# Startup rework: constants and weights moved to other DMA queues, a PE transpose for the value bias, restaggered chunk preparation, and a PE path for the last probability turn

A Trainium2 kernel in Tile, reviewed for correctness before it was run.

## The reference

~~~python
import numpy as np
import jax
import jax.numpy as jnp
def _softmax(x, axis=-1):
    return jax.nn.softmax(x, axis=axis)
def _gelu(x):
    return jax.nn.gelu(x, approximate=True)
def _silu(x):
    return jax.nn.silu(x)
def _sigmoid(x):
    return jax.nn.sigmoid(x)
def _layernorm(x, axis=-1, eps=1e-05):
    m = jnp.mean(x, axis=axis, keepdims=True)
    v = jnp.var(x, axis=axis, keepdims=True)
    return (x - m) / jnp.sqrt(v + eps)
def _scatter_add(tgt, idx, src, axis=0):
    return tgt.at[idx].add(src)
def _segment_sum(src, seg, n):
    return jax.ops.segment_sum(src, seg, n)
kernel_name = 'mk_prb_d1_jaxref_r4_4aa810'
def setup_inputs(seed: int=0):
    np.random.seed(seed)
    _w = jnp.asarray
    def _L0_attn_setup():
        import jax, jax.numpy as jnp
        import numpy as np
        B, S, HID = (1, 1024, 512)
        NH, D = (16, 128)
        RATIO, TOPK, WIN = (4, 8, 128)
        ROPE_DIM = D // 2
        EPS = 1e-06
        NEG = -1e+30
        def rmsnorm(x, w):
            return x * jax.lax.rsqrt(jnp.mean(x * x, axis=-1, keepdims=True) + EPS) * w
        def apply_rope(x, pos):
            half = ROPE_DIM // 2
            inv = 1.0 / 10000.0 ** (jnp.arange(half, dtype=x.dtype) * (2.0 / ROPE_DIM))
            ang = pos.astype(x.dtype)[:, None] * inv[None, :]
            cos, sin = (jnp.cos(ang), jnp.sin(ang))
            x1, x2, rest = (x[..., :half], x[..., half:ROPE_DIM], x[..., ROPE_DIM:])
            return jnp.concatenate([x1 * cos - x2 * sin, x1 * sin + x2 * cos, rest], axis=-1)
        key = jax.random.key(seed)
        ks = jax.random.split(key, 16)
        n = jax.random.normal
        s = 0.02
        return {'hidden_states': n(ks[0], (B, S, HID), jnp.float32), 'Wq': n(ks[1], (HID, NH * D)) * s, 'bq': jnp.zeros((NH * D,)), 'Wcmp': n(ks[2], (HID, 1)) * s, 'bcmp': jnp.zeros((1,)), 'Wk': n(ks[3], (HID, D)) * s, 'bk': jnp.zeros((D,)), 'Wv': n(ks[4], (HID, D)) * s, 'bv': jnp.zeros((D,)), 'Wlk': n(ks[5], (HID, NH * D)) * s, 'blk': jnp.zeros((NH * D,)), 'Wlv': n(ks[6], (HID, NH * D)) * s, 'blv': jnp.zeros((NH * D,)), 'qn_w': jnp.ones((D,)), 'kn_w': jnp.ones((D,)), 'Wo': n(ks[7], (NH * D, HID)) * s, 'bo': jnp.zeros((HID,))}
    _L0_attn_in = _L0_attn_setup()
    def _L0_ffn_setup():
        import jax, jax.numpy as jnp
        import numpy as np
        FP8 = jnp.float8_e4m3fn
        key = jax.random.key(seed)
        k1, k2 = jax.random.split(key)
        input1 = jax.random.normal(k1, (2, 1024, 512), dtype=jnp.float32)
        input2 = jax.random.normal(k2, (512, 512), dtype=jnp.float32)
        scale = jnp.array(0.5, dtype=jnp.float32)
        scale1 = jnp.array(0.5, dtype=jnp.float32)
        return {'input1': input1, 'input2': input2, 'scale': scale, 'scale1': scale1}
    _L0_ffn_in = _L0_ffn_setup()
    _d = {'L0_attn_hidden_states': _L0_attn_in['hidden_states'], 'L0_attn_Wq': _L0_attn_in['Wq'], 'L0_attn_bq': _L0_attn_in['bq'], 'L0_attn_Wcmp': _L0_attn_in['Wcmp'], 'L0_attn_bcmp': _L0_attn_in['bcmp'], 'L0_attn_Wk': _L0_attn_in['Wk'], 'L0_attn_bk': _L0_attn_in['bk'], 'L0_attn_Wv': _L0_attn_in['Wv'], 'L0_attn_bv': _L0_attn_in['bv'], 'L0_attn_Wlk': _L0_attn_in['Wlk'], 'L0_attn_blk': _L0_attn_in['blk'], 'L0_attn_Wlv': _L0_attn_in['Wlv'], 'L0_attn_blv': _L0_attn_in['blv'], 'L0_attn_qn_w': _L0_attn_in['qn_w'], 'L0_attn_kn_w': _L0_attn_in['kn_w'], 'L0_attn_Wo': _L0_attn_in['Wo'], 'L0_attn_bo': _L0_attn_in['bo'], 'L0_ffn_input2': _L0_ffn_in['input2'], 'L0_ffn_scale': _L0_ffn_in['scale'], 'L0_ffn_scale1': _L0_ffn_in['scale1']}
    _x0 = _d['L0_attn_hidden_states']
    _d['L0_attn_hidden_states'] = jax.random.normal(jax.random.fold_in(jax.random.key(seed), 1), (4, 1024, 512), dtype=_x0.dtype)
    del _x0
    return _d
def reference(L0_attn_hidden_states, L0_attn_Wq, L0_attn_bq, L0_attn_Wcmp, L0_attn_bcmp, L0_attn_Wk, L0_attn_bk, L0_attn_Wv, L0_attn_bv, L0_attn_Wlk, L0_attn_blk, L0_attn_Wlv, L0_attn_blv, L0_attn_qn_w, L0_attn_kn_w, L0_attn_Wo, L0_attn_bo, L0_ffn_input2, L0_ffn_scale, L0_ffn_scale1):
    def _L0_attn_ref(hidden_states, Wq, bq, Wcmp, bcmp, Wk, bk, Wv, bv, Wlk, blk, Wlv, blv, qn_w, kn_w, Wo, bo):
        import jax, jax.numpy as jnp
        import numpy as np
        B, S, HID = (1, 1024, 512)
        NH, D = (16, 128)
        RATIO, TOPK, WIN = (4, 8, 128)
        ROPE_DIM = D // 2
        EPS = 1e-06
        NEG = -1e+30
        def rmsnorm(x, w):
            return x * jax.lax.rsqrt(jnp.mean(x * x, axis=-1, keepdims=True) + EPS) * w
        def apply_rope(x, pos):
            half = ROPE_DIM // 2
            inv = 1.0 / 10000.0 ** (jnp.arange(half, dtype=x.dtype) * (2.0 / ROPE_DIM))
            ang = pos.astype(x.dtype)[:, None] * inv[None, :]
            cos, sin = (jnp.cos(ang), jnp.sin(ang))
            x1, x2, rest = (x[..., :half], x[..., half:ROPE_DIM], x[..., ROPE_DIM:])
            return jnp.concatenate([x1 * cos - x2 * sin, x1 * sin + x2 * cos, rest], axis=-1)
        Bq, Sq, _ = hidden_states.shape
        C = Sq // RATIO
        scale = 1.0 / jnp.sqrt(jnp.float32(D))
        pos = jnp.arange(Sq)
        q = (hidden_states @ Wq + bq).reshape(Bq, Sq, NH, D).transpose(0, 2, 1, 3)
        q = apply_rope(rmsnorm(q, qn_w), pos)
        w_log = (hidden_states @ Wcmp + bcmp).reshape(Bq, C, RATIO)
        w_cmp = jax.nn.softmax(w_log, axis=-1)
        entries = jnp.einsum('bcr,bcrh->bch', w_cmp, hidden_states.reshape(Bq, C, RATIO, HID))
        block_ends = jnp.arange(1, C + 1) * RATIO - 1
        ck = apply_rope(rmsnorm(entries @ Wk + bk, kn_w), block_ends)
        cv = entries @ Wv + bv
        sc = jnp.einsum('bhsd,bcd->bhsc', q, ck) * scale
        causal = block_ends[None, None, None, :] <= pos[None, None, :, None]
        sc = jnp.where(causal, sc, NEG)
        tv, ti = jax.lax.top_k(sc, TOPK)
        sel = (tv > NEG / 2).astype(sc.dtype)
        m = jnp.max(tv, axis=-1, keepdims=True)
        e = jnp.exp(tv - m) * sel
        pw = e / jnp.maximum(e.sum(axis=-1, keepdims=True), 1e-09)
        v_g = cv[jnp.arange(Bq)[:, None, None, None], ti]
        ctx_sparse = jnp.einsum('bhsk,bhskd->bhsd', pw, v_g)
        lk = apply_rope(rmsnorm((hidden_states @ Wlk + blk).reshape(Bq, Sq, NH, D).transpose(0, 2, 1, 3), kn_w), pos)
        lv = (hidden_states @ Wlv + blv).reshape(Bq, Sq, NH, D).transpose(0, 2, 1, 3)
        nc = Sq // WIN
        qc = q.reshape(Bq, NH, nc, WIN, D)
        def windowize(x):
            prev = jnp.pad(x, ((0, 0), (0, 0), (WIN, 0), (0, 0)))[:, :, :-WIN].reshape(Bq, NH, nc, WIN, D)
            cur = x.reshape(Bq, NH, nc, WIN, D)
            return jnp.concatenate([prev, cur], axis=3)
        kw, vw = (windowize(lk), windowize(lv))
        i = jnp.arange(WIN)[:, None]
        j = jnp.arange(2 * WIN)[None, :]
        rel = i + WIN - j
        band = (rel >= 0) & (rel <= WIN)
        kpos_ok = jnp.arange(nc)[:, None, None] * WIN - WIN + j[None] >= 0
        mask = band[None] & kpos_ok
        sl = jnp.einsum('bhcqd,bhckd->bhcqk', qc, kw) * scale
        sl = jnp.where(mask[None, None], sl, NEG)
        pl = jax.nn.softmax(sl, axis=-1)
        ctx_local = jnp.einsum('bhcqk,bhckd->bhcqd', pl, vw).reshape(Bq, NH, Sq, D)
        merged = (ctx_sparse + ctx_local) * 0.5
        out = merged.transpose(0, 2, 1, 3).reshape(Bq, Sq, NH * D) @ Wo + bo
        return out
    def _L0_ffn_ref(input1, input2, scale, scale1):
        import jax, jax.numpy as jnp
        import numpy as np
        FP8 = jnp.float8_e4m3fn
        q1 = (input1 * scale).astype(FP8)
        q2 = (input2 * scale1).astype(FP8)
        d1 = q1.astype(jnp.float32) * (1.0 / scale)
        d2 = q2.astype(jnp.float32) * (1.0 / scale1)
        return jnp.einsum('bmk,kn->bmn', d1, d2)
    x = L0_attn_hidden_states
    xn = _layernorm(x, axis=-1)
    x = x + _L0_attn_ref(xn, L0_attn_Wq, L0_attn_bq, L0_attn_Wcmp, L0_attn_bcmp, L0_attn_Wk, L0_attn_bk, L0_attn_Wv, L0_attn_bv, L0_attn_Wlk, L0_attn_blk, L0_attn_Wlv, L0_attn_blv, L0_attn_qn_w, L0_attn_kn_w, L0_attn_Wo, L0_attn_bo) + _L0_ffn_ref(xn, L0_ffn_input2, L0_ffn_scale, L0_ffn_scale1)
    return x
_drawn_inputs = setup_inputs
def setup_inputs(seed=0):
    import zlib
    import numpy as np
    out = dict(_drawn_inputs(seed))
    spreads = {'L0_attn_bq': (0.0, 0.8),
     'L0_attn_bk': (0.0, 0.8),
     'L0_attn_bv': (0.0, 0.8),
     'L0_attn_blk': (0.0, 0.8),
     'L0_attn_blv': (0.0, 0.8),
     'L0_attn_qn_w': (1.0, 0.6),
     'L0_attn_kn_w': (1.0, 0.6),
     'L0_attn_bo': (0.0, 0.8)}
    factors = {'L0_attn_Wq': 8.0,
     'L0_attn_Wcmp': 8.0,
     'L0_attn_Wk': 8.0,
     'L0_attn_Wv': 8.0,
     'L0_attn_Wlk': 8.0,
     'L0_attn_Wlv': 8.0,
     'L0_attn_Wo': 8.0}
    for name, (base, spread) in spreads.items():
        noise = np.random.default_rng([zlib.crc32(name.encode()), seed]).standard_normal(out[name].shape)
        drawn = base * np.exp(spread * noise) if base else spread * noise
        out[name] = jnp.asarray(drawn.astype(out[name].dtype))
    for name, factor in factors.items():
        out[name] = (out[name] * factor).astype(out[name].dtype)
    return out
~~~

## The kernel before

This version passed the check below.

~~~python
import math
from contextlib import ExitStack
import numpy as np
import concourse.bass as bass
import concourse.tile as tile
from concourse import mybir
from concourse.bass import ds, ts
from concourse.masks import make_identity
from concourse._compat import with_exitstack
F32 = mybir.dt.float32
BF16 = mybir.dt.bfloat16
U32 = mybir.dt.uint32
AF = mybir.ActivationFunctionType
ALU = mybir.AluOpType
AX = mybir.AxisListType
P = 128
D = 128
RATIO = 4
ROPE = 64
HALF = ROPE // 2
BLK = 32
NB = P // BLK
EPS_LN = 1e-5
EPS_RMS = 1e-6
NEG = -1e30
TAKEN = 3e38
TAKEN_FROM = 1e38
FP8_MIN_NORMAL = 2.0**-6
FP8_OVERFLOW = 1.1 * 2.0**119
@with_exitstack
def kernel_body(
    ctx: ExitStack,
    tc: tile.TileContext,
    hidden: bass.AP,
    Wq: bass.AP,
    bq: bass.AP,
    Wcmp: bass.AP,
    bcmp: bass.AP,
    Wk: bass.AP,
    bk: bass.AP,
    Wv: bass.AP,
    bv: bass.AP,
    Wlk: bass.AP,
    blk: bass.AP,
    Wlv: bass.AP,
    blv: bass.AP,
    qn_w: bass.AP,
    kn_w: bass.AP,
    Wo: bass.AP,
    bo: bass.AP,
    input2: bass.AP,
    scale: bass.AP,
    scale1: bass.AP,
    rope: bass.AP,
    rows: bass.AP,
    out: bass.AP,
):
    nc = tc.nc
    B, S, HID = hidden.shape
    NH = Wq.shape[1] // D
    KK = HID // P
    NCH = S // P
    NU = NH // 2
    NE = P // RATIO
    NT = B * NCH
    assert S // RATIO <= 2 * P and NU == 8 and HID == 512
    const = ctx.enter_context(tc.tile_pool(name="const", bufs=1))
    work = ctx.enter_context(tc.tile_pool(name="work", bufs=2))
    dram = ctx.enter_context(tc.tile_pool(name="dram", bufs=2, space=bass.MemoryType.DRAM))
    psum = ctx.enter_context(tc.tile_pool(name="psum", bufs=2, space=bass.MemoryType.PSUM))
    def blocks(v):
        return v.rearrange("p (b i) -> p b i", i=BLK)
    def scratch(name, shape=(P, 512), dtype=F32):
        return work.tile(list(shape), dtype, tag="scratch", name=name, bufs=3)
    def pp(name):
        return psum.tile([P, 512], F32, tag="pp", name=name, bufs=2)
    ctx.enter_context(tc.manual_schedule())
    x_tiles, angles = {}, {}
    def load_x(t):
        b, c = divmod(t, NCH)
        xt = work.tile([P, HID], F32, tag="x", name=f"x_{t}", bufs=3)
        nc.sync.dma_start(xt, hidden[b, ts(c, P), :])
        x_tiles[t] = xt
    def load_angles(t):
        c = t % NCH
        cs = work.tile([P, ROPE], F32, tag="cs", name=f"cs_{t}")
        nc.sync.dma_start(cs, rope[ts(c, P), :])
        cse = work.tile([NE, ROPE], F32, tag="cse", name=f"cse_{t}")
        nc.sync.dma_start(
            cse, rope.rearrange("(n r) f -> n r f", r=RATIO)[ts(c, NE), RATIO - 1, :]
        )
        angles[t] = (cs, cse)
    wqk_sb = [const.tile([P, KK, 512], F32, name=f"wqk_{u}") for u in range(NU)]
    wlv_sb = [const.tile([P, KK, 256], F32, name=f"wlv_{u}") for u in range(NU)]
    wo_sb = [const.tile([P, 2, HID], F32, name=f"wo_{u}") for u in range(NU)]
    def load_wqk(u, engine):
        for i, w in enumerate((Wq, Wlk)):
            engine.dma_start(
                wqk_sb[u][:, :, ts(i, 256)], w[:, ts(u, 256)].rearrange("(k p) n -> p k n", p=P)
            )
    def load_wlv(u, engine):
        engine.dma_start(wlv_sb[u], Wlv[:, ts(u, 256)].rearrange("(k p) n -> p k n", p=P))
    def load_wo(u, engine):
        engine.dma_start(wo_sb[u], Wo[ts(u, 256), :].rearrange("(h p) n -> p h n", p=P))
    load_x(0)
    load_wqk(0, nc.sync)
    load_angles(0)
    load_wlv(0, nc.sync)
    wkv_sb = const.tile([P, KK, 2 * D], F32, name="wkv_sb")
    nc.sync.dma_start(wkv_sb[:, :, 0:D], Wk.rearrange("(k p) n -> p k n", p=P))
    nc.sync.dma_start(wkv_sb[:, :, D : 2 * D], Wv.rearrange("(k p) n -> p k n", p=P))
    load_wqk(1, nc.sync)
    load_x(1)
    load_angles(1)
    load_wlv(1, nc.sync)
    load_wqk(2, nc.sync)
    load_wlv(2, nc.sync)
    bias_f = work.tile([P, 1024], F32, tag="probT", name="bias_f", bufs=1)[0:BLK, 0:512]
    nc.vector.memset(bias_f, 0.0)
    wcmp_sb = const.tile([P, KK], F32, name="wcmp_sb")
    with nc.allow_non_contiguous_dma(reason="512 words once"):
        nc.scalar.dma_start(wcmp_sb, Wcmp.rearrange("(k p) o -> p (k o)", p=P))
    nc.scalar.dma_start(bias_f[0:NU, 0:256], bq.rearrange("(u n) -> u n", u=NU))
    nc.scalar.dma_start(bias_f[0:NU, 256:512], blk.rearrange("(u n) -> u n", u=NU))
    nc.scalar.dma_start(bias_f[NU : NU + 1, 0:D], bk.partition_broadcast(1))
    nc.scalar.dma_start(bias_f[NU : NU + 1, D : 2 * D], bv.partition_broadcast(1))
    norm_w = const.tile([P, 2, D], F32, name="norm_w")
    nc.scalar.dma_start(norm_w[:, 0, :], qn_w.partition_broadcast(P))
    nc.scalar.dma_start(norm_w[:, 1, :], kn_w.partition_broadcast(P))
    bcmp_sb = const.tile([1, 1], F32, name="bcmp_sb")
    nc.scalar.dma_start(bcmp_sb, bcmp.partition_broadcast(1))
    scales = const.tile([P, 2], F32, name="scales")
    nc.scalar.dma_start(scales[:, 0:1], scale.partition_broadcast(P))
    nc.scalar.dma_start(scales[:, 1:2], scale1.partition_broadcast(P))
    nhalf = const.tile([P, 4], F32, name="nhalf")
    nc.vector.memset(nhalf, -0.5)
    ones = const.tile([1, P], F32, name="ones")
    nc.vector.memset(ones, 1.0)
    ident = const.tile([P, P], F32, name="ident")
    make_identity(nc, ident)
    ident_b = const.tile([P, P], BF16, name="ident_b")
    inv = const.tile([P, 1], F32, name="inv")
    bias_b = const.tile([P, 512], BF16, name="bias_b")
    nc.vector.memset(bias_b, 0.0)
    sel = const.tile([P, NU + 1], BF16, name="sel")
    mask_b = const.tile([P, 2 * P + NE], BF16, name="mask_b")
    bo_sb = const.tile([P, HID], F32, name="bo_sb")
    blvT = const.tile([P, NH], F32, name="blvT")
    def small_constants():
        nc.vector.tensor_copy(ident_b, ident)
        nc.vector.tensor_scalar(
            norm_w[:, 0, :], norm_w[:, 0, :], 1.0 / math.sqrt(D), None, ALU.mult
        )
        part = work.tile([P, 1024], F32, tag="probB", name="part", bufs=1).bitcast(BF16)
        part = part[0:BLK, 0:512]
        nc.vector.tensor_copy(bias_b[0:BLK, :], bias_f)
        nc.vector.tensor_tensor(bias_f, bias_f, bias_b[0:BLK, :], ALU.subtract)
        nc.vector.tensor_copy(part, bias_f)
        nc.vector.tensor_copy(bias_b[BLK : 2 * BLK, :], part)
        nc.vector.tensor_tensor(bias_f, bias_f, part, ALU.subtract)
        nc.vector.tensor_copy(bias_b[2 * BLK : 3 * BLK, :], bias_f)
        nc.vector.tensor_tensor(
            sel, ident[:, 0 : NU + 1], ident[:, BLK : BLK + NU + 1], ALU.add
        )
        nc.vector.tensor_tensor(
            sel, sel, ident[:, 2 * BLK : 2 * BLK + NU + 1], ALU.add
        )
    def masks():
        mask_f = scratch("mask_f")
        nc.gpsimd.memset(mask_f[:, 0 : 2 * P + NE], 0.0)
        for cols, step, base, mult in (
            (ds(0, P), 1, 0, -1),
            (ds(P, P), -1, 0, 1),
            (ds(2 * P, NE), -RATIO, 1 - RATIO, 1),
        ):
            n = NE if step == -RATIO else P
            nc.gpsimd.affine_select(
                out=mask_f[:, cols],
                in_=mask_f[:, cols],
                compare_op=ALU.is_ge,
                fill=NEG,
                base=base,
                pattern=[[step, n]],
                channel_multiplier=mult,
            )
        nc.vector.tensor_copy(mask_b, mask_f[:, 0 : 2 * P + NE])
    def late_constants():
        nc.gpsimd.dma_start(bo_sb, bo.partition_broadcast(P))
        with nc.allow_non_contiguous_dma(reason="2048 words once"):
            nc.gpsimd.dma_start(blvT, blv.rearrange("(h d) -> d h", d=D))
        nc.vector.tensor_scalar(blvT, blvT, 0.5, None, ALU.mult)
        nc.vector.tensor_tensor(inv, scales[:, 0:1], scales[:, 1:2], ALU.mult)
        nc.vector.reciprocal(inv, inv)
    def quantize(dst, src, scalar, tag):
        v = scratch(f"qv_{tag}") if tag[0] == "x" else src
        m = scratch(f"qm_{tag}")
        nc.vector.tensor_scalar(v, src, scalar, None, ALU.mult)
        nc.vector.tensor_scalar(
            m.bitcast(U32), v.bitcast(U32), 0x7F800000, None, ALU.bitwise_and
        )
        nc.vector.tensor_scalar(m, m, FP8_MIN_NORMAL, 1.5 * 2.0**20, ALU.max, ALU.mult)
        nc.gpsimd.tensor_tensor(v, v, m, ALU.add)
        yield
        nc.gpsimd.tensor_tensor(v, v, m, ALU.subtract)
        yield
        nc.gpsimd.tensor_scalar(m, v, FP8_OVERFLOW, 0.0, ALU.mult, ALU.mult)
        yield
        nc.gpsimd.tensor_tensor(dst, v, m, ALU.add)
        yield
    w2_sb = const.tile([P, KK, HID], BF16, name="w2_sb")
    def load_w2():
        for k in range(KK):
            w2f = scratch(f"w2f_{k}")
            nc.gpsimd.dma_start(w2f, input2[ts(k, P), :])
            yield from quantize(w2_sb[:, k, :], w2f, scales[:, 1:2], f"w2_{k}")
    def rstd_of(ss, n, mul, eps, name):
        r = work.tile([P, 4], F32, tag="rstd", name=name, bufs=4)
        r = r[: ss.shape[0], 0:n]
        nc.gpsimd.tensor_scalar(r, ss, mul, eps, ALU.mult, ALU.add)
        nc.gpsimd.tensor_tensor(r, r, nhalf[: ss.shape[0], 0:n], ALU.pow)
        return r
    def square_sum(acc, src, name):
        junk = work.tile([P, D], BF16, tag="junk", name=f"junk_{name}", bufs=1)
        nc.scalar.activation(junk[: src.shape[0]], src, AF.Square, accum_out=acc)
    def rotate(th, cs, nh, a, name):
        p = th.shape[0]
        a = a.rearrange("p (h t f) -> p h t f", h=nh, t=2)
        bb = work.tile([P, 4, 2, HALF], F32, tag="ropeb", name=f"rb_{name}", bufs=1)
        bb = bb[:p, 0:nh]
        x12 = th[:, :, 0:ROPE].rearrange("p h (t f) -> p h t f", t=2)
        def wide(v):
            return v.unsqueeze(1).unsqueeze(1).to_broadcast([p, nh, 2, HALF])
        nc.gpsimd.tensor_tensor(bb, x12, wide(cs[:, HALF:ROPE]), ALU.mult)
        nc.vector.tensor_tensor(a, x12, wide(cs[:, 0:HALF]), ALU.mult)
        nc.vector.tensor_tensor(x12[:, :, 0, :], a[:, :, 0, :], bb[:, :, 1, :], ALU.subtract)
        nc.vector.tensor_tensor(x12[:, :, 1, :], a[:, :, 1, :], bb[:, :, 0, :], ALU.add)
    entries = {}
    chunks = {}
    def chunk_prep(t):
        b, c = divmod(t, NCH)
        xt = x_tiles[t]
        if c == 0:
            entries[b] = (
                work.tile([P, 2 * P], F32, tag="ckT", name=f"ckT_{b}"),
                work.tile([P, 2, D], F32, tag="cv", name=f"cv_{b}"),
            )
        ckT, cv = entries[b]
        st = work.tile([P, 8], F32, tag="lnst", name=f"lnst_{t}")
        nc.vector.bn_stats(st[:, 0:6], xt)
        nc.vector.bn_aggr(st[:, 6:8], st[:, 0:6])
        r = rstd_of(st[:, 7:8], 1, 1.0, EPS_LN, f"lnr_{t}")
        yield "A0"
        if c == 0:
            nc.gpsimd.memset(cv, 0.0)
        yield "B0"
        xn = scratch(f"xn_{t}")
        nc.vector.tensor_scalar(xn, xt, st[:, 6:7], r, ALU.subtract, ALU.mult)
        yield "A1"
        xp = pp(f"xp_{t}")
        for k in range(KK):
            nc.tensor.transpose(xp[:, ts(k, P)], xn[:, ts(k, P)], ident)
        yield "B1"
        xnT = work.tile([P, KK, P], F32, tag="xnT", name=f"xnT_{t}")
        nc.scalar.copy(xnT.rearrange("p k s -> p (k s)"), xp)
        chunks[t] = xnT
        yield "A2"
        lp = pp(f"lp_{t}")
        for k in range(KK):
            nc.tensor.matmul(
                lp[0:1, 0:P],
                wcmp_sb[:, k : k + 1],
                xnT[:, k, :],
                start=(k == 0),
                stop=(k == KK - 1),
            )
        yield "B2"
        wlf = work.tile([P, P], F32, tag="few", name=f"wl_{t}", bufs=1)[0:1, :]
        wl = wlf.rearrange("p (n r) -> p n r", r=RATIO)
        red = work.tile([1, 2, NE], F32, tag="red", name=f"red_{t}", bufs=1)
        nc.vector.tensor_scalar(wlf, lp[0:1, 0:P], bcmp_sb[0:1, 0:1], None, ALU.add)
        nc.vector.tensor_reduce(red[:, 0, :], wl, AX.X, ALU.max)
        def over_r(v):
            return v.unsqueeze(2).to_broadcast([1, NE, RATIO])
        nc.vector.tensor_tensor(wl, wl, over_r(red[:, 0, :]), ALU.subtract)
        nc.scalar.activation(wlf, wlf, AF.Exp)
        yield "A3"
        yield "B3"
        nc.vector.tensor_reduce(red[:, 1, :], wl, AX.X, ALU.add)
        nc.vector.reciprocal(red[:, 1, :], red[:, 1, :])
        nc.vector.tensor_tensor(wl, wl, over_r(red[:, 1, :]), ALU.mult)
        yield "A4"
        wp = pp(f"wp_{t}")
        nc.tensor.matmul(wp[:, 0:P], ones, wlf, start=True, stop=True)
        yield "B4"
        prod = scratch(f"prod_{t}", (P, KK, P))
        nc.vector.tensor_tensor(
            prod, xnT, wp[:, 0:P].unsqueeze(1).to_broadcast([P, KK, P]), ALU.mult
        )
        entT = work.tile([P, KK, NE], F32, tag="entT", name=f"entT_{t}", bufs=1)
        nc.vector.tensor_reduce(
            entT.rearrange("p k n -> p (k n)"),
            prod.rearrange("p k (n r) -> p (k n) r", r=RATIO),
            AX.X,
            ALU.add,
        )
        yield "A5"
        ep = pp(f"ep_{t}")
        for k in range(KK):
            nc.tensor.matmul(
                ep[0:NE, 0 : 2 * D],
                entT[:, k, :],
                wkv_sb[:, k, :],
                start=(k == 0),
                stop=False,
            )
        nc.tensor.matmul(
            ep[0:NE, 0 : 2 * D],
            sel[:, NU : NU + 1].to_broadcast([P, NE]),
            bias_b[:, 0 : 2 * D],
            start=False,
            stop=True,
        )
        yield "B5"
        g, o = divmod(c * NE, P)
        nc.scalar.copy(cv[o : o + NE, g, :], ep[0:NE, D : 2 * D])
        ess = work.tile([NE, 1], F32, tag="ess", name=f"ess_{t}", bufs=1)
        square_sum(ess, ep[0:NE, 0:D], f"e{t}")
        er = rstd_of(ess, 1, 1.0 / D, EPS_RMS, f"er_{t}")
        ck = work.tile([NE, 1, D], F32, tag="ck", name=f"ck_{t}", bufs=1)
        nc.scalar.copy(ck[:, 0, :], ep[0:NE, 0:D])
        yield "A6"
        yield "B6"
        nc.vector.scalar_tensor_tensor(
            ck[:, 0, :], ck[:, 0, :], er, norm_w[0:NE, 1, :], ALU.mult, ALU.mult
        )
        ra = work.tile([P, P], F32, tag="few", name=f"ra_e{t}", bufs=1)[0:NE, 0:ROPE]
        rotate(ck, angles[t][1], 1, ra, f"e{t}")
        yield "A7"
        cp = pp(f"cp_{t}")
        nc.tensor.transpose(cp[:, 0:NE], ck[:, 0, :], ident[:NE, :NE])
        yield "B7"
        nc.vector.tensor_copy(ckT[:, ts(c, NE)], cp[:, 0:NE])
        yield "A8"
    def chunk_eight(t):
        xt, xnT = x_tiles[t], chunks[t]
        x8 = work.tile([P, KK * P], BF16, tag="x8", name=f"x8_{t}", bufs=1)
        src = xnT.rearrange("p k s -> p (k s)")
        yield from quantize(x8, src, scales[:, 0:1], f"x_{t}")
        fp = pp(f"fp_{t}")
        for k in range(KK):
            nc.tensor.matmul(
                fp, x8[:, ts(k, P)], w2_sb[:, k, :], start=(k == 0), stop=(k == KK - 1)
            )
        yield
        f = scratch(f"f_{t}")
        nc.vector.scalar_tensor_tensor(f, fp, inv, bo_sb, ALU.mult, ALU.add)
        nc.gpsimd.tensor_tensor(xt, xt, f, ALU.add)
    units = {}
    def place(n):
        return divmod(n, NU)
    def queries(n):
        t, u = place(n)
        xnT = chunks[t]
        qp = psum.tile([P, 512], F32, tag="qp", name=f"qp_{n}")
        for k in range(KK):
            nc.tensor.matmul(qp, xnT[:, k, :], wqk_sb[u][:, k, :], start=(k == 0), stop=False)
        nc.tensor.matmul(
            qp, sel[:, u : u + 1].to_broadcast([P, P]), bias_b, start=False, stop=True
        )
        ss = work.tile([P, 4], F32, tag="ss", name=f"ss_{n}")
        units[n] = {"qp": qp, "ss": ss}
    def squares(n, heads):
        w = units[n]
        for i in heads:
            square_sum(w["ss"][:, i : i + 1], w["qp"][:, ts(i, D)], f"{n}_{i}")
    def spread(n):
        w = units[n]
        w["r"] = rstd_of(w["ss"], 4, 1.0 / D, EPS_RMS, f"r_{n}")
    def normalize(n):
        t, u = place(n)
        w = units[n]
        qp, r = w.pop("qp"), w["r"]
        th = work.tile([P, 4, D], F32, tag="th", name=f"th_{n}", bufs=1)
        for i in range(4):
            nc.vector.scalar_tensor_tensor(
                th[:, i, :],
                qp[:, ts(i, D)],
                r[:, i : i + 1],
                norm_w[:, i // 2, :],
                ALU.mult,
                ALU.mult,
            )
        thb = work.tile([P, NB, 2, 2 * BLK], F32, tag="thb", name=f"thb_{n}", bufs=1)
        spare = thb.rearrange("p b t x -> p (b t x)")[:, 0 : 4 * ROPE]
        rotate(th, angles[t][0], 4, spare, f"{n}")
        w["th"], w["thb"] = th, thb
    def turn_keys(n):
        w = units[n]
        th = w.pop("th").rearrange("p g (b i) -> p b g i", i=BLK)
        thb = w.pop("thb")
        nc.vector.transpose(
            thb[:, :, 0, :].rearrange("p b (i g) -> p b g i", g=2), th[:, :, 0:2, :]
        )
        nc.vector.transpose(
            thb[:, :, 1, :].rearrange("p b (g i) -> p b g i", g=2), th[:, :, 2:4, :]
        )
        turned = dram.tile([NB, NB, BLK, 4 * BLK], F32, tag="qk", name=f"qk_{n}")
        for a in range(NB):
            nc.sync.dma_start(
                turned[a].rearrange("b j x -> j b x"),
                thb[ds(a * BLK, BLK)].rearrange("p b t x -> p b (t x)"),
            )
        w["turned"] = turned
    def fetch_keys(n):
        w = units[n]
        turned = w.pop("turned").rearrange("a b j (t x) -> t (b j) a x", t=2)
        qT = work.tile([P, NB, 2 * BLK], F32, tag="qT", name=f"qT_{n}")
        lkT = work.tile([P, NB, 2 * BLK], F32, tag="lkT", name=f"lkT_{n}", bufs=NU + 2)
        nc.sync.dma_start(qT, turned[0])
        nc.sync.dma_start(lkT, turned[1])
        w["qT"], w["lkT"] = qT.rearrange("p a (i g) -> p (a i) g", g=2), lkT
    def values_of(n):
        t, u = place(n)
        xnT = chunks[t]
        vp = pp(f"vp_{n}")
        for k in range(KK):
            nc.tensor.matmul(
                vp[:, 0:256],
                xnT[:, k, :],
                wlv_sb[u][:, k, :],
                start=(k == 0),
                stop=(k == KK - 1),
            )
        units[n]["vp"] = vp
    def keep_values(n):
        w = units[n]
        lv = work.tile([P, 2, D], F32, tag="lv", name=f"lv_{n}", bufs=NU + 2)
        nc.scalar.copy(lv.rearrange("p h d -> p (h d)"), w.pop("vp")[:, 0:256])
        w["lv"] = lv
    heads = {}
    probs = [work.tile([P, 512], F32, name=f"prob_{h}", bufs=1) for h in range(2)]
    def columns(n):
        t, _ = place(n)
        c = t % NCH
        lo = 0 if c else P
        m = (c + 1) * NE
        return c, m, ds(lo, 2 * P - lo), ds(2 * P, m)
    def scores(n, h):
        t, _ = place(n)
        c, m, loc, spa = columns(n)
        w = units[n]
        qT, lkT = w["qT"], w["lkT"]
        ckT, _ = entries[t // NCH]
        sc = psum.tile([P, 512], F32, tag="sc", name=f"sc_{n}_{h}")
        q = qT[:, :, h]
        nc.tensor.matmul(sc[:, loc], ident_b, mask_b[:, loc], start=True, stop=False)
        if c:
            nc.tensor.matmul(
                blocks(sc[:, 0:P]),
                q,
                units[n - NU]["lkT"][:, :, ds(h * BLK, BLK)],
                start=False,
                stop=False,
            )
        nc.tensor.matmul(
            blocks(sc[:, P : 2 * P]), q, lkT[:, :, ds(h * BLK, BLK)], start=False, stop=True
        )
        nc.tensor.matmul(sc[:, spa], q, ckT[:, 0:m], start=True, stop=False)
        nc.tensor.matmul(
            sc[:, ds(2 * P + m - NE, NE)],
            ident_b,
            mask_b[:, 2 * P : 2 * P + NE],
            start=False,
            stop=True,
        )
        heads[n, h] = {"sc": sc}
    def weigh(n, h):
        c, m, loc, spa = columns(n)
        w = heads[n, h]
        sc = w.pop("sc")
        top = work.tile([P, 8], F32, tag="top", name=f"top_{n}_{h}")
        neg = work.tile([P, 2], F32, tag="neg", name=f"neg_{n}_{h}")
        tot = work.tile([P, 2], F32, tag="tot", name=f"tot_{n}_{h}", bufs=3)
        taken = work.tile([P, 2 * P], BF16, tag="taken", name=f"taken_{n}_{h}")
        prob = probs[h]
        if n % (NU * NCH) == 0:
            nc.gpsimd.memset(prob[:, 2 * P + NE : 4 * P], 0.0)
        nc.vector.reduce_max(neg[:, 0:1], sc[:, loc], AX.X, negate=True)
        nc.vector.max(top, sc[:, spa])
        nc.vector.tensor_scalar(neg[:, 1:2], top[:, 0:1], -1.0, 1e29, ALU.mult, ALU.min)
        nc.vector.match_replace(taken[:, 0:m], top, sc[:, spa], TAKEN)
        nc.scalar.activation(
            prob[:, loc], sc[:, loc], AF.Exp, bias=neg[:, 0:1], accum_out=tot[:, 0:1]
        )
        nc.scalar.activation(prob[:, spa], sc[:, spa], AF.Exp, bias=neg[:, 1:2])
        w.update(tot=tot, taken=taken, prob=prob)
    def settle(n, h):
        c, m, loc, spa = columns(n)
        w = heads[n, h]
        tot, taken, prob = w["tot"], w["taken"], w["prob"]
        nc.vector.scalar_tensor_tensor(
            prob[:, spa],
            taken[:, 0:m],
            TAKEN_FROM,
            prob[:, spa],
            ALU.is_ge,
            ALU.mult,
            accum_out=tot[:, 1:2],
        )
        nc.vector.tensor_scalar(tot, tot, 1e-9, None, ALU.max)
        nc.vector.reciprocal(tot, tot)
        nc.vector.tensor_scalar(prob[:, spa], prob[:, spa], tot[:, 1:2], None, ALU.mult)
    def settle_window(n, h):
        _, _, loc, _ = columns(n)
        prob, tot = heads[n, h]["prob"], heads[n, h]["tot"]
        nc.scalar.mul(prob[:, loc], prob[:, loc], tot[:, 0:1])
    def parts_of(n):
        c, m, _, _ = columns(n)
        return range(0 if c else 1, 3 if m <= P else 4)
    def of_heads(tile_, n):
        g = 2 * len(parts_of(n))
        return tile_[:, 0 : NB * g * BLK].rearrange("p (b g i) -> p b g i", g=g, i=BLK)
    def turn(n):
        parts = parts_of(n)
        g = len(parts)
        pb = work.tile([P, 1024], F32, tag="probB", name=f"probB_{n}", bufs=1)
        pb = of_heads(pb, n)
        for h in range(2):
            prob = heads.pop((n, h))["prob"]
            nc.vector.transpose(
                pb[:, :, ds(h * g, g), :],
                prob[:, parts[0] * P : (parts[-1] + 1) * P].rearrange(
                    "p (g b i) -> p b g i", b=NB, i=BLK
                ),
            )
        turned = dram.tile([P, 1024], F32, tag="pr", name=f"pr_{n}")
        turned = turned[:, 0 : NB * 2 * g * BLK]
        nc.sync.dma_start(turned, pb.rearrange("p b g i -> p (b g i)"))
        units[n]["pr"] = turned
    def fetch(n):
        probT = work.tile([P, 1024], F32, tag="probT", name=f"probT_{n}", bufs=1)
        probT = of_heads(probT, n)
        turned = units[n].pop("pr").rearrange("(a j) (b x) -> b j a x", a=NB, b=NB)
        for b in range(NB):
            nc.sync.dma_start(
                probT[ds(b * BLK, BLK)].rearrange("j a g i -> j a (g i)"), turned[b]
            )
        units[n]["probT"] = probT
    def values(n):
        t, _ = place(n)
        _, cv = entries[t // NCH]
        w, parts = units[n], parts_of(n)
        cp = psum.tile([P, 2, P], F32, tag="ctx", name=f"cp_{n}", bufs=1)
        probT = w.pop("probT")
        for h in range(2):
            for i in parts:
                if i < 2:
                    v = (w if i else units[n - NU])["lv"][:, h, :]
                else:
                    v = cv[:, i - 2, :]
                nc.tensor.matmul(
                    blocks(cp[:, h, :]),
                    v,
                    probT[:, :, h * len(parts) + i - parts[0], :],
                    start=(i == parts[0]),
                    stop=(i == parts[-1]),
                )
        w["cp"] = cp
    def keep_context(n):
        _, u = place(n)
        w = units[n]
        cT = work.tile([P, 2, P], F32, tag="cT", name=f"cT_{n}", bufs=1)
        cp = w.pop("cp")
        for h in range(2):
            nc.scalar.activation(
                cT[:, h, :],
                cp[:, h, :],
                AF.Identity,
                bias=blvT[:, 2 * u + h : 2 * u + h + 1],
                scale=0.5,
            )
        w["cT"] = cT
    outs = {}
    def to_output(n):
        t, u = place(n)
        b, c = divmod(t, NCH)
        if u == 0:
            outs[t] = psum.tile([P, HID], F32, tag="out", name=f"op_{t}", bufs=1)
        op, cT = outs[t], units[n].pop("cT")
        for h in range(2):
            nc.tensor.matmul(
                op,
                cT[:, h, :],
                wo_sb[u][:, h, :],
                start=(u == 0 and h == 0),
                stop=(u == NU - 1 and h == 1),
            )
        if u == NU - 1:
            xt = x_tiles[t]
            nc.vector.tensor_tensor(xt, xt, op, ALU.add)
            nc.sync.dma_start(out[b, ts(c, P), :], xt)
    NN = NT * NU
    running = []
    def steps(n=1):
        for g in running:
            for _ in range(n):
                next(g, None)
    def until(g, step):
        for at in g:
            if at == step:
                break
    def for_unit(n, *todo):
        if 0 <= n < NN:
            for f, *more in todo:
                f(n, *more)
    first, eight_weights = chunk_prep(0), load_w2()
    until(first, "A2")
    small_constants()
    until(first, "B2")
    masks()
    for s in range(-2, NN + 2):
        t, u = place(s)
        if s == -1:
            running = [chunk_prep(1)]
        if u == 6 and 0 <= t and t + 2 < NT:
            running = [*running[-2:], chunk_prep(t + 2)]
        if u == 2 and 0 <= t < NT:
            running = [*running[-2:], chunk_eight(t)]
        if u == 3 and 0 <= t and t + 2 < NT:
            load_x(t + 2)
        for_unit(s, (scores, 0), (scores, 1))
        for_unit(s - 2, (keep_context,))
        for_unit(s, (weigh, 0), (weigh, 1))
        for_unit(s + 2, (queries,))
        for_unit(s, (settle, 0), (settle, 1))
        if s == -2:
            until(first, "A4")
        steps()
        for_unit(s + 2, (squares, (0, 1, 2, 3)), (spread,))
        for_unit(s, (settle_window, 0), (settle_window, 1))
        for_unit(s - 2, (to_output,))
        if s == -2:
            until(first, "A5")
        if s == -1:
            until(first, "A7")
        steps()
        for_unit(s, (turn,))
        for_unit(s + 1, (values_of,))
        for_unit(s + 2, (normalize,))
        for_unit(s - 1, (values,))
        for_unit(s, (fetch,))
        for_unit(s + 2, (turn_keys,), (fetch_keys,))
        for_unit(s + 1, (keep_values,))
        if s == -1:
            until(first, "A8")
        if s < NU:
            if s < 2:
                for _ in range(4):
                    next(eight_weights, None)
            if s == -1:
                late_constants()
            if 3 <= s + 5 < NU:
                load_wqk(s + 5, nc.gpsimd)
            if 3 <= s + 4 < NU:
                load_wlv(s + 4, nc.gpsimd)
            if 0 <= s + 1 < NU:
                load_wo(s + 1, nc.gpsimd)
        if u == 6 and 0 <= t and t + 2 < NT:
            load_angles(t + 2)
        units.pop(s - 1 - NU, None)
_INS = [
    "L0_attn_hidden_states", "L0_attn_Wq", "L0_attn_bq", "L0_attn_Wcmp", "L0_attn_bcmp",
    "L0_attn_Wk", "L0_attn_bk", "L0_attn_Wv", "L0_attn_bv", "L0_attn_Wlk", "L0_attn_blk",
    "L0_attn_Wlv", "L0_attn_blv", "L0_attn_qn_w", "L0_attn_kn_w", "L0_attn_Wo", "L0_attn_bo",
    "L0_ffn_input2", "L0_ffn_scale", "L0_ffn_scale1",
]
_OUTS = [((4, 1024, 512), "float32")]
def _constants(seq):
    freq = np.float32(1.0) / np.float32(10000.0) ** (
        np.arange(HALF, dtype=np.float32) * np.float32(2.0 / ROPE)
    )
    ang = np.arange(seq, dtype=np.float32)[:, None] * freq[None, :]
    rope = np.concatenate([np.cos(ang), np.sin(ang)], axis=1).astype(np.float32)
    r = np.arange(P) % 32
    rows = [(r // 3 == s) for s in range(3)] + [(r % 3 == k) for k in range(3)]
    return {"rope": rope, "rows": np.stack(rows, axis=1).astype(np.float32)}
def kernel(**inputs):
    import concourse.bacc as _bacc
    from concourse.bass_utils import run_bass_kernel_spmd as _run
    nc = _bacc.Bacc("TRN2", target_bir_lowering=False, num_devices=1)
    given = {name: np.ascontiguousarray(inputs[name]).reshape(np.shape(inputs[name]) or (1,)) for name in _INS}
    given.update(_constants(given[_INS[0]].shape[1]))
    arrays, args = {}, []
    for name, a in given.items():
        arrays[f"in_{name}_dram"] = a
        args.append(
            nc.dram_tensor(
                f"in_{name}_dram", a.shape, mybir.dt.from_np(a.dtype), kind="ExternalInput"
            ).ap()
        )
    for i, (shape, dtype) in enumerate(_OUTS):
        dt = mybir.dt.from_np(np.dtype(dtype))
        args.append(nc.dram_tensor(f"out_{i}_dram", shape, dt, kind="ExternalOutput").ap())
    with tile.TileContext(nc) as tc:
        kernel_body(tc, *args)
    r = _run(nc, [arrays], core_ids=[0])
    return r.results[0]["out_0_dram"]
~~~

## The change

The change shortens the start and the tail of the kernel. The strided 2048-word load of `blv` becomes a contiguous `[16, 128]` load that TensorE transposes. The raw `input2` rows are staged in `wo_sb` tiles not yet needed, and the remaining weight loads move from the gpsimd queue to the scalar queue. `chunk_prep` is restaggered so that each PSUM result is written in one half step and read in a later one, and chunk 1 starts one unit earlier. The last unit turns its probabilities with PE transposes instead of a round trip through DRAM.

~~~diff
--- before.py
+++ after.py
@@ -103,15 +103,15 @@
     def load_wo(u, engine):
         engine.dma_start(wo_sb[u], Wo[ts(u, 256), :].rearrange("(h p) n -> p h n", p=P))
     load_x(0)
     load_wqk(0, nc.sync)
+    load_x(1)
     load_angles(0)
     load_wlv(0, nc.sync)
     wkv_sb = const.tile([P, KK, 2 * D], F32, name="wkv_sb")
     nc.sync.dma_start(wkv_sb[:, :, 0:D], Wk.rearrange("(k p) n -> p k n", p=P))
     nc.sync.dma_start(wkv_sb[:, :, D : 2 * D], Wv.rearrange("(k p) n -> p k n", p=P))
     load_wqk(1, nc.sync)
-    load_x(1)
     load_angles(1)
     load_wlv(1, nc.sync)
     load_wqk(2, nc.sync)
     load_wlv(2, nc.sync)
@@ -126,8 +126,10 @@
     nc.scalar.dma_start(bias_f[NU : NU + 1, D : 2 * D], bv.partition_broadcast(1))
     norm_w = const.tile([P, 2, D], F32, name="norm_w")
     nc.scalar.dma_start(norm_w[:, 0, :], qn_w.partition_broadcast(P))
     nc.scalar.dma_start(norm_w[:, 1, :], kn_w.partition_broadcast(P))
+    blv_n = work.tile([P, D], F32, tag="few", name="blv_n", bufs=1)[0:NH, :]
+    nc.scalar.dma_start(blv_n, blv.rearrange("(h d) -> h d", h=NH))
     bcmp_sb = const.tile([1, 1], F32, name="bcmp_sb")
     nc.scalar.dma_start(bcmp_sb, bcmp.partition_broadcast(1))
     scales = const.tile([P, 2], F32, name="scales")
     nc.scalar.dma_start(scales[:, 0:1], scale.partition_broadcast(P))
@@ -146,9 +148,8 @@
     mask_b = const.tile([P, 2 * P + NE], BF16, name="mask_b")
     bo_sb = const.tile([P, HID], F32, name="bo_sb")
     blvT = const.tile([P, NH], F32, name="blvT")
     def small_constants():
-        nc.vector.tensor_copy(ident_b, ident)
         nc.vector.tensor_scalar(
             norm_w[:, 0, :], norm_w[:, 0, :], 1.0 / math.sqrt(D), None, ALU.mult
         )
         part = work.tile([P, 1024], F32, tag="probB", name="part", bufs=1).bitcast(BF16)
@@ -184,14 +185,14 @@
                 channel_multiplier=mult,
             )
         nc.vector.tensor_copy(mask_b, mask_f[:, 0 : 2 * P + NE])
     def late_constants():
-        nc.gpsimd.dma_start(bo_sb, bo.partition_broadcast(P))
-        with nc.allow_non_contiguous_dma(reason="2048 words once"):
-            nc.gpsimd.dma_start(blvT, blv.rearrange("(h d) -> d h", d=D))
-        nc.vector.tensor_scalar(blvT, blvT, 0.5, None, ALU.mult)
+        nc.scalar.dma_start(bo_sb, bo.partition_broadcast(P))
         nc.vector.tensor_tensor(inv, scales[:, 0:1], scales[:, 1:2], ALU.mult)
         nc.vector.reciprocal(inv, inv)
+        bp = pp("blvT_ps")
+        nc.tensor.transpose(bp[:, 0:NH], blv_n, ident[:NH, :NH])
+        nc.scalar.activation(blvT, bp[:, 0:NH], AF.Copy, scale=0.5)
     def quantize(dst, src, scalar, tag):
         v = scratch(f"qv_{tag}") if tag[0] == "x" else src
         m = scratch(f"qm_{tag}")
         nc.vector.tensor_scalar(v, src, scalar, None, ALU.mult)
@@ -207,13 +208,12 @@
         yield
         nc.gpsimd.tensor_tensor(dst, v, m, ALU.add)
         yield
     w2_sb = const.tile([P, KK, HID], BF16, name="w2_sb")
-    def load_w2():
+    w2_raw = [wo_sb[NU // 2 + k][:, 0, :] for k in range(KK)]
+    def round_w2():
         for k in range(KK):
-            w2f = scratch(f"w2f_{k}")
-            nc.gpsimd.dma_start(w2f, input2[ts(k, P), :])
-            yield from quantize(w2_sb[:, k, :], w2f, scales[:, 1:2], f"w2_{k}")
+            yield from quantize(w2_sb[:, k, :], w2_raw[k], scales[:, 1:2], f"w2_{k}")
     def rstd_of(ss, n, mul, eps, name):
         r = work.tile([P, 4], F32, tag="rstd", name=name, bufs=4)
         r = r[: ss.shape[0], 0:n]
         nc.gpsimd.tensor_scalar(r, ss, mul, eps, ALU.mult, ALU.add)
@@ -255,16 +255,17 @@
         yield "B0"
         xn = scratch(f"xn_{t}")
         nc.vector.tensor_scalar(xn, xt, st[:, 6:7], r, ALU.subtract, ALU.mult)
         yield "A1"
+        yield "B1"
         xp = pp(f"xp_{t}")
         for k in range(KK):
             nc.tensor.transpose(xp[:, ts(k, P)], xn[:, ts(k, P)], ident)
-        yield "B1"
+        yield "A2"
         xnT = work.tile([P, KK, P], F32, tag="xnT", name=f"xnT_{t}")
         nc.scalar.copy(xnT.rearrange("p k s -> p (k s)"), xp)
         chunks[t] = xnT
-        yield "A2"
+        yield "B2"
         lp = pp(f"lp_{t}")
         for k in range(KK):
             nc.tensor.matmul(
                 lp[0:1, 0:P],
@@ -272,9 +273,9 @@
                 xnT[:, k, :],
                 start=(k == 0),
                 stop=(k == KK - 1),
             )
-        yield "B2"
+        yield "A3"
         wlf = work.tile([P, P], F32, tag="few", name=f"wl_{t}", bufs=1)[0:1, :]
         wl = wlf.rearrange("p (n r) -> p n r", r=RATIO)
         red = work.tile([1, 2, NE], F32, tag="red", name=f"red_{t}", bufs=1)
         nc.vector.tensor_scalar(wlf, lp[0:1, 0:P], bcmp_sb[0:1, 0:1], None, ALU.add)
@@ -282,17 +283,17 @@
         def over_r(v):
             return v.unsqueeze(2).to_broadcast([1, NE, RATIO])
         nc.vector.tensor_tensor(wl, wl, over_r(red[:, 0, :]), ALU.subtract)
         nc.scalar.activation(wlf, wlf, AF.Exp)
-        yield "A3"
         yield "B3"
         nc.vector.tensor_reduce(red[:, 1, :], wl, AX.X, ALU.add)
         nc.vector.reciprocal(red[:, 1, :], red[:, 1, :])
         nc.vector.tensor_tensor(wl, wl, over_r(red[:, 1, :]), ALU.mult)
         yield "A4"
+        yield "B4"
         wp = pp(f"wp_{t}")
         nc.tensor.matmul(wp[:, 0:P], ones, wlf, start=True, stop=True)
-        yield "B4"
+        yield "A5"
         prod = scratch(f"prod_{t}", (P, KK, P))
         nc.vector.tensor_tensor(
             prod, xnT, wp[:, 0:P].unsqueeze(1).to_broadcast([P, KK, P]), ALU.mult
         )
@@ -302,9 +303,9 @@
             prod.rearrange("p k (n r) -> p (k n) r", r=RATIO),
             AX.X,
             ALU.add,
         )
-        yield "A5"
+        yield "B5"
         ep = pp(f"ep_{t}")
         for k in range(KK):
             nc.tensor.matmul(
                 ep[0:NE, 0 : 2 * D],
@@ -319,29 +320,31 @@
             bias_b[:, 0 : 2 * D],
             start=False,
             stop=True,
         )
-        yield "B5"
+        yield "A6"
+        yield "B6"
         g, o = divmod(c * NE, P)
         nc.scalar.copy(cv[o : o + NE, g, :], ep[0:NE, D : 2 * D])
         ess = work.tile([NE, 1], F32, tag="ess", name=f"ess_{t}", bufs=1)
         square_sum(ess, ep[0:NE, 0:D], f"e{t}")
         er = rstd_of(ess, 1, 1.0 / D, EPS_RMS, f"er_{t}")
         ck = work.tile([NE, 1, D], F32, tag="ck", name=f"ck_{t}", bufs=1)
         nc.scalar.copy(ck[:, 0, :], ep[0:NE, 0:D])
-        yield "A6"
-        yield "B6"
+        yield "A7"
+        yield "B7"
         nc.vector.scalar_tensor_tensor(
             ck[:, 0, :], ck[:, 0, :], er, norm_w[0:NE, 1, :], ALU.mult, ALU.mult
         )
         ra = work.tile([P, P], F32, tag="few", name=f"ra_e{t}", bufs=1)[0:NE, 0:ROPE]
         rotate(ck, angles[t][1], 1, ra, f"e{t}")
-        yield "A7"
+        yield "A8"
+        yield "B8"
         cp = pp(f"cp_{t}")
         nc.tensor.transpose(cp[:, 0:NE], ck[:, 0, :], ident[:NE, :NE])
-        yield "B7"
+        yield "A9"
         nc.vector.tensor_copy(ckT[:, ts(c, NE)], cp[:, 0:NE])
-        yield "A8"
+        yield "B9"
     def chunk_eight(t):
         xt, xnT = x_tiles[t], chunks[t]
         x8 = work.tile([P, KK * P], BF16, tag="x8", name=f"x8_{t}", bufs=1)
         src = xnT.rearrange("p k s -> p (k s)")
@@ -536,8 +539,24 @@
         turned = dram.tile([P, 1024], F32, tag="pr", name=f"pr_{n}")
         turned = turned[:, 0 : NB * 2 * g * BLK]
         nc.sync.dma_start(turned, pb.rearrange("p b g i -> p (b g i)"))
         units[n]["pr"] = turned
+    def turn_last(n):
+        parts = parts_of(n)
+        g = len(parts)
+        probT = work.tile([P, 1024], F32, tag="probT", name=f"probT_{n}", bufs=1)
+        probT = of_heads(probT, n)
+        for h in range(2):
+            prob = heads.pop((n, h))["prob"]
+            tp = pp(f"tp_{n}_{h}")
+            for i in range(g):
+                nc.tensor.transpose(tp[:, ts(i, P)], prob[:, ts(parts[i], P)], ident)
+            copy = nc.vector.tensor_copy if h else nc.scalar.copy
+            copy(
+                probT[:, :, ds(h * g, g), :],
+                tp[:, 0 : g * P].rearrange("p (g a i) -> p a g i", a=NB, i=BLK),
+            )
+        units[n]["probT"] = probT
     def fetch(n):
         probT = work.tile([P, 1024], F32, tag="probT", name=f"probT_{n}", bufs=1)
         probT = of_heads(probT, n)
         turned = units[n].pop("pr").rearrange("(a j) (b x) -> b j a x", a=NB, b=NB)
@@ -612,60 +631,64 @@
     def for_unit(n, *todo):
         if 0 <= n < NN:
             for f, *more in todo:
                 f(n, *more)
-    first, eight_weights = chunk_prep(0), load_w2()
-    until(first, "A2")
+    first, rounding = chunk_prep(0), round_w2()
+    until(first, "A1")
+    nc.vector.tensor_copy(ident_b, ident)
+    until(first, "B2")
     small_constants()
-    until(first, "B2")
+    until(first, "B3")
     masks()
     for s in range(-2, NN + 2):
         t, u = place(s)
-        if s == -1:
-            running = [chunk_prep(1)]
-        if u == 6 and 0 <= t and t + 2 < NT:
+        if u == 6 and t + 2 < NT:
             running = [*running[-2:], chunk_prep(t + 2)]
-        if u == 2 and 0 <= t < NT:
+        if u == 3 and 0 <= t < NT:
             running = [*running[-2:], chunk_eight(t)]
         if u == 3 and 0 <= t and t + 2 < NT:
             load_x(t + 2)
         for_unit(s, (scores, 0), (scores, 1))
         for_unit(s - 2, (keep_context,))
         for_unit(s, (weigh, 0), (weigh, 1))
         for_unit(s + 2, (queries,))
         for_unit(s, (settle, 0), (settle, 1))
-        if s == -2:
-            until(first, "A4")
+        if s < 0:
+            until(first, "B5" if s == -2 else "B7")
         steps()
         for_unit(s + 2, (squares, (0, 1, 2, 3)), (spread,))
         for_unit(s, (settle_window, 0), (settle_window, 1))
         for_unit(s - 2, (to_output,))
-        if s == -2:
-            until(first, "A5")
+        steps()
+        if s < NN - 1:
+            for_unit(s, (turn,))
         if s == -1:
-            until(first, "A7")
-        steps()
-        for_unit(s, (turn,))
+            until(first, "B8")
         for_unit(s + 1, (values_of,))
+        if s == -1:
+            until(first, "B9")
         for_unit(s + 2, (normalize,))
         for_unit(s - 1, (values,))
-        for_unit(s, (fetch,))
+        if s < NN - 1:
+            for_unit(s, (fetch,))
+        else:
+            for_unit(s, (turn_last,))
         for_unit(s + 2, (turn_keys,), (fetch_keys,))
         for_unit(s + 1, (keep_values,))
-        if s == -1:
-            until(first, "A8")
         if s < NU:
-            if s < 2:
-                for _ in range(4):
-                    next(eight_weights, None)
             if s == -1:
                 late_constants()
+                for k in range(KK):
+                    nc.scalar.dma_start(w2_raw[k], input2[ts(k, P), :])
+            if 0 <= s < KK:
+                for _ in range(4):
+                    next(rounding, None)
             if 3 <= s + 5 < NU:
-                load_wqk(s + 5, nc.gpsimd)
+                load_wqk(s + 5, nc.scalar)
             if 3 <= s + 4 < NU:
-                load_wlv(s + 4, nc.gpsimd)
+                load_wlv(s + 4, nc.scalar)
             if 0 <= s + 1 < NU:
-                load_wo(s + 1, nc.gpsimd)
+                load_wo(s + 1, nc.scalar)
         if u == 6 and 0 <= t and t + 2 < NT:
             load_angles(t + 2)
         units.pop(s - 1 - NU, None)
 _INS = [
~~~

## The check

The check is the build for the chip, then a run in the instruction-level simulator with its race detector on. The run must end, and the outputs must be finite and agree with the reference within bounds. The ways it can end:

A. it passes
B. a data race: two accesses to the same memory (SBUF, PSUM or DRAM) that nothing orders, a PSUM bank conflict among them
C. a semaphore race: a wait that different increments can meet, or an increment or clear that is not ordered with a wait and can change what the wait sees
D. deadlock or hang: instructions wait on each other for ever, whether the build finds the cycle, the simulator stops, or the run times out
E. NaN or inf turns up in an output or on the way
F. wrong values: finite, but they differ from the reference by more than the check allows
G. a read of memory that was never written or still holds another tile's data, or an access out of bounds
H. the build refuses the kernel: no space, an operand or instruction that the hardware rules do not allow, or a check of the builder such as low-precision accumulation
I. the chip stops the program with an error

## The review, before the run

**Least trusted place: tag `few`, which has one slot.** The new `blv_n = work.tile([P, D], F32, tag="few", name="blv_n", bufs=1)[0:NH, :]` shares its slot with `wl_{t}` and `ra_e{t}`, which also use `tag="few"` and `bufs=1`. Order of use:

1. `blv_n` is first written by the scalar-queue DMA in the prologue, so it takes the only slot.
2. `until(first, "B3")` runs `chunk_prep(0)` through `nc.vector.tensor_scalar(wlf, lp[0:1, 0:P], ...)`. This is the first write of `wl_0` and needs the slot.
3. At s = -2, `until(first, "B5")` issues `nc.tensor.matmul(wp[:, 0:P], ones, wlf, ...)`, which reads `wl_0`.
4. At s = -1, `until(first, "B8")` writes `ra_e0`, which needs the slot again.
5. Only later at s = -1 does `late_constants()` issue `nc.tensor.transpose(bp[:, 0:NH], blv_n, ident[:NH, :NH])`, the only read of `blv_n`.

A tile's slot is released after all its accessors. `wl_0` therefore waits for the transpose in step 5. That transpose stands behind the `wp_0` matmul in PE order under `tc.manual_schedule()`, and that matmul waits for `wl_0`. This is a cycle.

Reordering would not break it. `bp` comes from tag `pp`, whose tiles are first written in code order, and `wp_0` precedes `bp`. The chain `wl_0` → `blv_n` release → `bp` → `wp_0` → `wl_0` still closes.

The old code had no such tile, because `blvT` was loaded directly into the `const` pool. `bias_f` (tag `probT`) and `part` (tag `probB`) borrow slots in the same way. Both are last read in `small_constants()`, before the first `probT_0` or `probB_0`, so they are safe.

**Other places checked:**

- `w2_raw` uses `wo_sb[4..7][:, 0, :]`. Four `next(rounding)` calls at each of s = 0..3 finish one k per unit. `load_wo(4)` comes at s = 3 after k = 3, and Tile tracks the write-after-read. Safe.
- `w2_sb` is complete at s = 3. `chunk_eight(0)` starts at s = 3, and its fifth `next`, the `fp` matmul, falls at s = 5. Safe.
- `chunk_prep` now has 20 yields, two per unit, so it takes ten units. Chunk t+2 starts at 8t+6 and ends at 8t+15, while the first `scores` for it are at 8t+16. `running[-2:]` keeps it throughout. `place(-2)` is (-1, 6), so chunk 1 does start at s = -2.
- `xnT` has two slots. `xnT_{t+2}` is first written at s = 8t+8, and the last read of `xnT_t` is `values_of(8t+7)` at s = 8t+6. Safe.
- `x` has three slots. The load of `x_{t+2}` at s = 8t+3 follows the output store of `x_{t-1}` at 8t+1. Safe.
- `scratch` has three slots. `xn_1` is written at s = -1 and read at s = 0, before the first `qm_w2` tile. No cycle.
- `pp` has two slots. Each result is now read at most two half steps after it is written, with no two other `pp` tiles pending between. Safe apart from the `bp` chain above.
- `turn_last`: the last unit has c = 7 and m = 256, so there are four parts and `tp` fills 512 fp32, exactly one bank. The `p (g a i) -> p a g i` copy matches the layout that `values` reads. Both heads fill all eight groups.
- The bias transpose has `[16, 128]` input, `ident[:16, :16]` and `[128, 16]` fp32 output. The 0.5 factor is kept by `AF.Copy, scale=0.5`. Shapes and values are right.
- `ident_b` is copied before its first use in the mask matmul of `scores`.

The numerics are not meaningfully changed. The slot cycle should be reported by the build before any simulation.

Chances: A 5%, B 1%, C 1%, D 84%, E 1%, F 2%, G 4%, H 2%, I 0%.

Forecast: D.

## The result

The version deadlocked.

~~~text
DeadlockException: Deadlock detected!
Tile wl_0_188 (needed by I-190, InstTensorScalarPtr from kernel.py::281) is waiting for a slot of tag 'few' of pool 'work' (bufs=1); all of that tag's slots are held by blv_n_127.
If the tiles on a line above must be live at the same time, raise bufs= for their tag or give some of them another tag.
  line 727, in kernel: with tile.TileContext(nc) as tc:
~~~

## The repair

A later version passed the same check. Against the failing version:

~~~diff
--- before.py
+++ after.py
@@ -127,7 +127,7 @@
     norm_w = const.tile([P, 2, D], F32, name="norm_w")
     nc.scalar.dma_start(norm_w[:, 0, :], qn_w.partition_broadcast(P))
     nc.scalar.dma_start(norm_w[:, 1, :], kn_w.partition_broadcast(P))
-    blv_n = work.tile([P, D], F32, tag="few", name="blv_n", bufs=1)[0:NH, :]
+    blv_n = work.tile([P, 2, P], F32, tag="cT", name="blv_n", bufs=1)[0:NH, 0, :]
     nc.scalar.dma_start(blv_n, blv.rearrange("(h d) -> h d", h=NH))
     bcmp_sb = const.tile([1, 1], F32, name="bcmp_sb")
     nc.scalar.dma_start(bcmp_sb, bcmp.partition_broadcast(1))
~~~

## Why

**The fault.** The change allocates `blv_n = work.tile([P, D], F32, tag="few", name="blv_n", bufs=1)[0:NH, :]`. Tag `few` of pool `work` has one slot, and `chunk_prep` already uses it for `wl_{t}` and `ra_e{t}`. The old code loaded `blvT` straight into the `const` pool, so nothing held that slot for long.

In code order:

1. The prologue writes `blv_n` with `nc.scalar.dma_start(blv_n, blv.rearrange("(h d) -> h d", h=NH))`. This is the first write in tag `few`, so `blv_n` becomes the holder.
2. `until(first, "B3")` resumes `chunk_prep(0)` past the `lp` matmuls. It reaches `nc.vector.tensor_scalar(wlf, lp[0:1, 0:P], bcmp_sb[0:1, 0:1], None, ALU.add)`, the first write of `wl_0`. This is the waiter.
3. At s = -2, `until(first, "B5")` reaches `nc.tensor.matmul(wp[:, 0:P], ones, wlf, start=True, stop=True)`, which reads `wl_0`.
4. At s = -1, `late_constants()` reaches `nc.tensor.transpose(bp[:, 0:NH], blv_n, ident[:NH, :NH])`, the only read of `blv_n`.

The slot is released only after every accessor of `blv_n`, so `wl_0` waits for step 4. Step 4 cannot move ahead of step 3. Its output `bp` has tag `pp`, the tag of `wp_0`, and tiles of one tag are first written in code order. The first write of `wp_0` is the matmul of step 3, which needs `wl_0`. The circle is `wl_0`, the release of `blv_n`, the transpose into `bp`, the `wp_0` matmul, `wl_0`.

The message shows the first link: `wl_0_188`, needed by an `InstTensorScalarPtr`, waits for a slot of `few`, and all slots "are held by blv_n_127". The later links come from reading the code, because the message does not say why the holder stays.

**The repair.** It changes one line and gives `blv_n` tag `cT`, shape `[P, 2, P]`, sliced `[0:NH, 0, :]`. The slice is still `[16, 128]`, so the DMA and the transpose are unaffected.

The other tiles of tag `cT` are those of `keep_context`, called with `s - 2`. The first, `cT_0`, is therefore written at s = 2, after the transpose of s = -1 has read `blv_n`. That write also takes `blvT` as its bias, and `blvT` is made from `blv_n`, so here the wait for the slot agrees with the data flow. The shape equals that of the other `cT` tiles, so the tag grows by nothing. Tag `few` goes back to `wl` and `ra_e` alone.

This cures the fault. The long-lived tile no longer stands between a producer and a consumer that come before its own last read.

**What is unrelated.** The diff against the failing version touches only that line, and the later version passed. The moved weight loads, `w2_raw` in `wo_sb`, the restaggered yields, `turn_last` and the early start of chunk 1 all stayed, so none of them caused the deadlock by itself.

**Not settled.** The message suggests raising `bufs=` as another way out. Two slots in `few` would leave one for `wl_0` and `ra_e0`, but this was not run. Running the transpose before `until(first, "B3")` was not run either.

## On a chip

The build stops at `with tile.TileContext(nc) as tc:`, as the tool message shows, so no program reaches a chip. By the code, if the slot were handed over without the wait, `wl_0` would overwrite row 0 of `blv_n` and `ra_e0` the first 64 columns of all 16 rows, leaving `blvT` wrong; this was not run.

## The review in hindsight

The review was right in both letter and cause. Its deciding step was to list every user of tag `few` in order of first write and set the only read of `blv_n` beside them. That put the read at step 5, inside `late_constants()`, behind two later tenants of a one-slot tag. The tool names the same waiter and the same holder.

A second step made the forecast firm. The review asked whether the transpose could run earlier and closed that with the `pp` order, "`wp_0` precedes `bp`". A late last read alone does not make a cycle; the reader must also depend on the waiter.

It also compared the other borrowed slots, `bias_f` and `part`, and found their last reads before the next tenant. The repair puts `blv_n` into the same pattern. No real flaw appears in the steps that led to the forecast.

## What to carry to other kernels

When a change lets a setup tile borrow the tag of a working tile, list the tag's tiles in order of first write and find the borrower's last read. With `bufs=1`, that read must come before the next tile's first write or, if it stands later in the code, must not depend on that next tile, including through the engine order under `tc.manual_schedule()` or the slot order of another tag such as `pp`. In the repair the lender is `cT`, whose next tile is first written after the borrower's last read; check the same for any other lender.
